# A change to a kernel

A Trainium2 kernel in raw Bass. Each change is traced through the code before it is run; then its result is given, and at the end why.

## The inputs

From the reference program:

~~~python
kernel_name = 'mk_conv_seq_d2_conv_nchw128_r2_251faa'
~~~

The reference program's inputs, by name, type and shape:

~~~text
x: float32 [8, 64, 64, 64]
L0_conv_k_td: float32 [9, 64, 64]
L0_conv_k_dt: float32 [9, 64, 64]
L0_conv_k_lr: float32 [9, 64, 64]
L0_conv_k_rl: float32 [9, 64, 64]
L1_conv_w_fc1: float32 [16, 64]
L1_conv_ln1_w: float32 [16]
L1_conv_ln1_b: float32 [16]
L1_conv_w_fc2: float32 [1600, 16]
L1_conv_ln2_w: float32 [64]
L1_conv_ln2_b: float32 [64]
L1_conv_w_expand: float32 [256, 64]
L1_conv_w_shrink: float32 [64, 256]
L1_conv_grn_gamma: float32 [256]
L1_conv_grn_beta: float32 [256]
~~~

## The kernel

This version passes the check below. Parts that the changes do not touch are left out, as marked.

~~~python
import math
from contextlib import ExitStack
import concourse.bass as bass
from concourse import mybir
F32 = mybir.dt.float32
F32R = mybir.dt.float32r
BF16 = mybir.dt.bfloat16
ALU = mybir.AluOpType
ACT = mybir.ActivationFunctionType
AX = mybir.AxisListType
P = 128
B, C, H, W = 8, 64, 64, 64
TAPS = 9
REACH = 2
OFFSETS = 2 * REACH + 1
WP, HP = W // 2, H // 2
PADDED = WP + 2 * REACH
LINE = B * WP
UNROLL = 12
ROWS_A_LOAD = 4
SLOTS = 4
STAGES = 3
LOADS = H // ROWS_A_LOAD
BG = B // 2
K = 5
KD = 3
CR, CE = C // 4, 4 * C
HALVES = CE // P
EPS = 1e-6
T_GROUP = P // CR
T_GROUPS = -(-K * K // T_GROUP)
UNITS = 2 * B
ROWS = HP // 2
UCOLS = ROWS * W
CROWS = ROWS // 2
COLS = CROWS * W
SUBS = 2
STAT_COLS = UCOLS // 4 // SUBS
XW, XJ = W + K - 1, HP + 2
PE_TAPS = [(1, s) for s in range(K)]
DVE_TAPS = [("cross", 0), ("cross", 1), ("cross", 3), ("cross", 4), ("up", 0), ("up", 4), ("down", 0), ("down", 4),
            ("cross", 2)]
MIDDLE = [("down", 2), ("up", 2)]
ACT_TAPS = [MIDDLE + [("up", 1), ("down", 1)], MIDDLE[::-1] + [("up", 1), ("down", 1)]]
POOL_TAPS = [("up", 3), ("down", 3)]
def build(nc, x, k_td, k_dt, k_lr, k_rl, fc1, ln1_w, ln1_b, fc2, ln2_w, ln2_b,
          expand, shrink, gamma, beta, out):
    with ExitStack() as ctx:
        ctx.enter_context(nc.allow_non_contiguous_dma(reason="small parameters and rows of images"))
        psum = ctx.enter_context(nc.psum_tensor("psum", [P, 8, 512], F32))
        bank = [psum[:, i, :] for i in range(8)]
        def sb(name, shape, dt=F32):
            return ctx.enter_context(nc.sbuf_tensor(name, shape, dt))
        kept = dict(
# ... lines 55 to 57 left out
            centre=sb("centre", [P, 2, C]),
            line_sum=sb("line_sum", [P, B, HP]),
            pick=sb("pick", [P, 32 + 2 * SUBS - 2]),
            mean_ce=sb("mean_ce", [P, 1]),
            fc1_t=sb("fc1_t", [P, CR]),
            ln1_wb=sb("ln1_wb", [B, 2, CR]),
            fc2_t=sb("fc2_t", [P, T_GROUPS, P]),
            own_t=sb("own_t", [P, T_GROUP]),
            expand_t=sb("expand_t", [P, HALVES, P]),
            shrink_t=sb("shrink_t", [P, HALVES, C]),
            ln2=sb("ln2", [P, 2]),
            gamma=sb("gamma", [P, HALVES]),
            beta=sb("beta", [P, HALVES]),
            spread=sb("spread", [P, 4 * SUBS, P]),
        )
        scans(nc, bank, kept, x, (k_td, k_dt, k_lr, k_rl), fc1, ln1_w, ln1_b, fc2, ln2_w, ln2_b,
              expand, shrink, gamma, beta)
        block_two(nc, psum, kept, out)
def scans(nc, bank, kept, x, kernels, fc1, ln1_w, ln1_b, fc2, ln2_w, ln2_b,
          expand, shrink, gamma, beta):
    ident = kept["ident"]
    x_flat = kept["x"][:, :, :, :].rearrange("p b j w -> p b (j w)")
    by_w = x_flat.rearrange("p b (h i) -> p b h i", i=WP)
    line_ps, prep_ps = bank[0:SLOTS], bank[SLOTS:8]
    with ExitStack() as ctx:
        def sb(name, shape, dt=F32):
            return ctx.enter_context(nc.sbuf_tensor(name, shape, dt))
        def sem(name):
            return ctx.enter_context(nc.semaphore(name))
        by_h = sb("by_h", [P, B, W, HP])
        stage = sb("stage", [P, STAGES, BG, ROWS_A_LOAD, W])
        taps = sb("taps", [P, 4, OFFSETS, 2, C])
        taps_hi = sb("taps_hi", [P, 4, OFFSETS, P], F32R)
# ... lines 91 to 121 left out
        N_PARAMS = 15
# ... lines 123 to 142 left out
        def row_of(s, k):
            return k if s % 2 == 0 else k * -1 + (counts[s] - 1)
        def line_of(s, k):
            return line(s, row_of(s, k))
        block = ctx.enter_context(nc.Block())
        @block.sync
        def _(sp):
            def load(n):
                for g in range(2):
                    sp.dma_start(
                        stage[C * g:C * g + C, n % STAGES, :, :, :].rearrange("c b h w -> c b (h w)"),
                        x[BG * g:BG * g + BG, :, ROWS_A_LOAD * n:ROWS_A_LOAD * (n + 1), :]
                        .rearrange("b c h w -> c b (h w)")).then_inc(x_loaded[n % STAGES], 16)
            def load_taps(s):
                k = kernels[s].rearrange("t i o -> i t o")
                for pi in range(2):
                    for po in range(2):
                        lo = pi - po
                        d0 = 1 if lo < 0 else 0
                        n = OFFSETS - abs(lo)
                        t0 = lo + 2 * d0
                        sp.dma_start(taps[C * pi:C * pi + C, s, d0:d0 + n, po, :],
                                     k[:, t0:t0 + 2 * n - 1:2, :]).then_inc(taps_loaded[s], 16)
            load(0)
            sp.wait_ge(taps_zero, 1)
            load_taps(0)
            load(1)
            load_taps(1)
            load(2)
            for s in range(2, 4):
                load_taps(s)
            sp.dma_start(fc1_in[:, 0, :], fc1).then_inc(params, 16)
            sp.dma_start(fc1_in[:, 1, :], fc1).then_inc(params, 16)
            for h in range(2):
                sp.dma_start(fc2_in[C * h:C * h + C, :],
                             fc2.rearrange("(c t) r -> c (t r)", t=K * K)).then_inc(params, 16)
                sp.dma_start(expand_in[:, :, h, :],
                             expand.rearrange("(m o) c -> o m c", m=HALVES)).then_inc(params, 16)
                sp.dma_start(ln2[C * h:C * h + C, 0:1],
                             ln2_w.rearrange("(c a) -> c a", a=1)).then_inc(params, 16)
                sp.dma_start(ln2[C * h:C * h + C, 1:2],
                             ln2_b.rearrange("(c a) -> c a", a=1)).then_inc(params, 16)
            sp.dma_start(shrink_in[:, :], shrink).then_inc(params, 16)
            sp.dma_start(kept["gamma"][:, :], gamma.rearrange("(m o) -> o m", m=HALVES)).then_inc(params, 16)
            sp.dma_start(kept["beta"][:, :], beta.rearrange("(m o) -> o m", m=HALVES)).then_inc(params, 16)
            for i, v in enumerate((ln1_w, ln1_b)):
                sp.dma_start(kept["ln1_wb"][:, i, :],
                             v.rearrange("(a r) -> a r", a=1).to_broadcast([B, CR])).then_inc(params, 16)
            for n in range(STAGES, LOADS):
                sp.wait_ge(x_spread, 4 * (n - STAGES + 1))
                load(n)
        @block.gpsimd
        def _(pool):
            pool.memset(ident[:, :], 0.0).then_inc(ident_zero, 1)
            pool.wait_ge(ident_zero, 1)
            pool.affine_select(out=ident[:, :], in_=ident[:, :], compare_op=ALU.not_equal, fill=1.0,
                               base=0, pattern=[[-1, P]], channel_multiplier=1).then_inc(ident_ready, 1)
            pool.memset(kept["pick"][:, :], 0.0)
            pool.memset(kept["mean_ce"][:, :], 1.0 / CE)
            pool.memset(kept["centre"][:, :, :], 0.0).then_inc(consts, 1)
            own = kept["own_t"][:, :]
            pool.memset(own, 1.0).then_inc(mask_step, 1)
            pool.wait_ge(mask_step, 1)
            pool.affine_select(out=own, in_=own, compare_op=ALU.is_ge, fill=0.0, base=0,
                               pattern=[[-CR, T_GROUP]], channel_multiplier=1).then_inc(mask_step, 1)
            pool.wait_ge(mask_step, 2)
            pool.affine_select(out=own, in_=own, compare_op=ALU.is_ge, fill=0.0, base=CR - 1,
                               pattern=[[CR, T_GROUP]], channel_multiplier=-1).then_inc(mask_step, 1)
            def step(s, k, slot):
                n = first[s] + k
                x_line = line_of(s, k)
                pool.wait_ge(high_ready, n + 1)
                pool.tensor_tensor(rest[:, slot % 2, :].rearrange("p (b i) -> p b i", b=B), x_line,
                                   line_hi[:, (slot + 1) % SLOTS, :, REACH:REACH + WP].bitcast(F32),
                                   ALU.subtract).then_inc(rest_ready, 1)
            def add_line(n, last_line):
                pool.wait_ge(line_done, n)
                pool.wait_ge(summed, n - first[3])
                pool.tensor_tensor(line_sum, line_sum, last_line, ALU.add).then_inc(summed, 1)
            def step_and_sum(s, k, slot):
                step(s, k, slot)
                if not isinstance(k, int) or k > 0:
                    add_line(first[s] + k, kept_line(s, k * -1 + counts[s]))
            for s in range(3):
                run(pool, s, step)
            line_sum = kept["line_sum"][:, :, :]
            pool.wait_ge(line_done, first[3])
            pool.tensor_copy(line_sum, line(3, W - 1)).then_inc(summed, 1)
            run(pool, 3, step_and_sum)
            add_line(first[3] + counts[3], kept_line(3, 0))
        @block.scalar
        def _(act):
# ... lines 235 to 246 left out
            def turn(r, j, hp, count):
                if count is not None:
                    act.wait_ge(line_done, count)
                for p in range(2):
# ... lines 251 to 255 left out
                    src = (by_w[C * p:C * p + C, :, r, :] if isinstance(r, int) else
                           by_w[C * p:C * p + C, :, bass.ds(r, 1), :].rearrange("c b a i -> c b (a i)"))
                    act.activation(dst, src, ACT.Copy).then_inc(turned, 1)
            def split_taps(s):
                act.wait_ge(taps_loaded[s], 64)
# ... lines 261 to 274 left out
            def turn_line(i, u):
                turn(i * -UNROLL + (H - u), i * (-UNROLL // 2) + (H - u) // 2, (H - u) % 2,
                     first[1] + u - 1 + UNROLL * i)
# ... lines 278 to 308 left out
            def split_low(s):
                dve.tensor_tensor(taps_lo[:, s, :, :], taps[:, s, :, :, :].rearrange("p d o c -> p d (o c)"),
                                  taps_hi[:, s, :, :].bitcast(F32), ALU.subtract).then_inc(taps_ready, 1)
# ... lines 312 to 385 left out
        def _(pe):
            def main_product(s, k, slot):
                n = first[s] + k
                if not isinstance(n, int) or n > 0:
                    pe.wait_ge(high_ready, n)
                for d in range(OFFSETS):
                    mm = pe.matmul(line_ps[slot][:, 0:LINE], taps_hi[:, s, d, :],
                                   line_hi[:, slot, :, d:d + WP], start=(d == 0), stop=(d == OFFSETS - 1))
                mm.then_inc(main_done, 1)
            def low_products(s, k, slot):
                n = first[s] + k
                for d in range(OFFSETS):
                    pe.matmul(line_ps[slot][:, 0:LINE], taps_lo[:, s, d, :],
                              line_hi[:, slot, :, d:d + WP], start=False, stop=False,
                              skip_group_check=True)
                if not isinstance(n, int) or n > 0:
                    pe.wait_ge(low_ready, n)
                for d in range(OFFSETS):
                    mm = pe.matmul(line_ps[slot][:, 0:LINE], taps_hi[:, s, d, :],
                                   line_lo[:, slot, :, d:d + WP], start=False, stop=(d == OFFSETS - 1),
                                   skip_group_check=True)
                mm.then_inc(low_done, 1)
            def step(s, k, slot):
                main_product(s, k + 1, (slot + 1) % SLOTS)
                low_products(s, k, slot)
            def scan(s):
                main_product(s, 0, first[s] % SLOTS)
                for k in range(head[s] - 1):
                    step(s, k, (first[s] + k) % SLOTS)
                with pe.Fori(0, counts[s] // UNROLL) as i:
                    for u in range(UNROLL):
                        step(s, UNROLL * i + (head[s] - 1 + u), (first[s] + head[s] - 1 + u) % SLOTS)
                pe.wait_ge(high_ready, first[s] + counts[s])
                low_products(s, counts[s] - 1, (first[s] + counts[s] - 1) % SLOTS)
            def prepare():
                pe.wait_ge(params, 16 * N_PARAMS)
                pe.wait_ge(ident_ready, 1)
                for m in range(HALVES):
                    pe.transpose(prep_ps[0][:, m * P:(m + 1) * P],
                                 expand_in[:, m, :, :].rearrange("o a c -> o (a c)"), ident[:, :])
                for m in range(HALVES):
                    pe.transpose(prep_ps[1][:, m * C:(m + 1) * C], shrink_in[:, m * P:(m + 1) * P], ident[0:C, 0:C])
                pe.transpose(prep_ps[1][:, HALVES * C:HALVES * C + CR], fc1_in[:, :, :].rearrange("r a c -> r (a c)"),
                             ident[0:CR, 0:CR])
                for g in range(T_GROUPS):
                    n = min(P, K * K * CR - g * P)
                    mm = pe.transpose(prep_ps[2][0:n, g * P:(g + 1) * P], fc2_in[:, g * P:g * P + n], ident[:, :])
                mm.then_inc(prep_mm, 1)
            pe.wait_ge(line_zero, 1)
            pe.wait_ge(taps_ready, 1)
            scan(0)
            pe.wait_ge(taps_ready, 2)
            scan(1)
            prepare()
            pe.wait_ge(taps_ready, 3)
            pe.wait_ge(line_zero, 2)
            scan(2)
            pe.wait_ge(taps_ready, 4)
            scan(3)
def block_two(nc, psum, kept, out):
# ... lines 446 to 448 left out
    with ExitStack() as ctx:
        def sb(name, shape, dt=F32):
            return ctx.enter_context(nc.sbuf_tensor(name, shape, dt))
        def sem(name):
            return ctx.enter_context(nc.semaphore(name))
        N_DVE, N_ACT, N_POOL = len(DVE_TAPS), len(ACT_TAPS[0]), len(POOL_TAPS)
        PART_STEPS = N_ACT - 1 + N_POOL
        VAR_STEPS = 2
        WIDE = 3
        RESP_STEPS = 5
        x_hi = sb("x_hi", [P, 2, ROWS, XW], F32R)
        x_lo = sb("x_lo", [P, 2, ROWS, XW], F32R)
        dyn_hi = sb("dyn_hi", [P, 2, len(PE_TAPS), 2, C], F32R)
        dyn_lo = sb("dyn_lo", [P, 2, len(PE_TAPS), 2, C], F32R)
        crossed = sb("crossed", [P, 2, ROWS, W])
        prod = sb("prod", [P, N_ACT - 1, ROWS, W])
        own = sb("own", [P, ROWS, W])
        part = sb("part", [P, 2, ROWS, W])
        inner = sb("inner", [P, 2, ROWS, W])
        squares = sb("squares", [P, UCOLS])
        mean_sq = sb("mean_sq", [P, STAT_COLS])
        var = sb("var", [P, STAT_COLS])
        std = sb("std", [P, STAT_COLS])
        rstd = sb("rstd", [P, STAT_COLS])
        normed = sb("normed", [P, 2, COLS])
        wide = sb("wide", [P, HALVES, 2, WIDE, UCOLS])
        energy = sb("energy", [P, HALVES, 2])
        resp = sb("resp", [P, 6, HALVES])
        shrink_now = sb("shrink_now", [P, HALVES, C])
        expand_w = sb("expand_w", [P, HALVES, P])
# ... lines 479 to 513 left out
        squared = sem("squared")
        stats_done = sem("stats_done")
        mean_squared = sem("mean_squared")
        var_step = sem("var_step")
        std_ready = sem("std_ready")
        rstd_ready = sem("rstd_ready")
        wide_done = sem("wide_done")
        normed_ready = sem("normed_ready")
        exp_done = sem("exp_done")
        gelu_done = sem("gelu_done")
        energy_ready = sem("energy_ready")
        energy_summed = sem("energy_summed")
        resp_root = sem("resp_root")
        resp_step = sem("resp_step")
        resp_mean = sem("resp_mean")
        out_done = sem("out_done")
        finished = sem("finished")
        stored = sem("stored")
        SLOTS_RUN = range(-1, UNITS + 3)
        def place(u, kind, col):
            b, h = u // 2, u % 2
            dw = col - 2
            w0, w1 = max(0, -dw), min(W, W - dw)
            j0, j1 = ROWS * h, ROWS * (h + 1)
            if kind == "up":
                lo = max(j0, 1)
                return (x[:, b, lo - 1:j1 - 1, w0 + dw:w1 + dw], slice(lo - j0, ROWS), slice(w0, w1),
                        tap_all[:, col, b:b + 1])
            if kind == "down":
                hi = min(j1, HP - 1)
                return (x[:, b, j0 + 1:hi + 1, w0 + dw:w1 + dw], slice(0, hi - j0), slice(w0, w1),
                        tap_all[:, (K - 1) * K + col, b:b + 1])
            return crossed[:, h, :, w0 + dw:w1 + dw], slice(0, ROWS), slice(w0, w1), tap_cross[:, col, b:b + 1]
        block = ctx.enter_context(nc.Block())
        @block.sync
        def _(sp):
            o = out.rearrange("b c (j p) w -> b p c j w", p=2)
            def cross(u):
                b, h = u // 2, u % 2
                if u >= 2:
                    sp.wait_ge(tap_step, N_DVE * (u - 1))
                lo, hi = max(ROWS * h - 1, 0), min(ROWS * (h + 1) + 1, HP)
                sp.dma_start(crossed[0:C, h, ROWS - (ROWS * (h + 1) - 1 - lo):ROWS, :],
                             x[C:P, b, lo:ROWS * (h + 1) - 1, :]).then_inc(crossed_loaded[h], 16)
                sp.dma_start(crossed[C:P, h, 0:hi - ROWS * h - 1, :],
                             x[0:C, b, ROWS * h + 1:hi, :]).then_inc(crossed_loaded[h], 16)
            def store(u):
                b, j = u // 2, ROWS * (u % 2)
                sp.wait_ge(finished, 2 * (u + 1))
                for p in range(2):
                    sp.dma_start(o[b, p][:, j:j + ROWS, :], x[C * p:C * p + C, b, j:j + ROWS, :]).then_inc(stored, 16)
            cross(0)
            for s in SLOTS_RUN:
                if s + 2 < UNITS:
                    cross(s + 2)
                if s >= 3:
                    store(s - 3)
            sp.wait_ge(stored, 32 * UNITS)
        @block.gpsimd
        def _(pool):
            for t in (x_hi, x_lo):
                for w in (0, W + 2):
                    pool.memset(t[:, :, :, w:w + 2].bitcast(F32), 0.0)
            pool.memset(eps_col[:, :], EPS).then_inc(pads, 1)
            def split_low(u):
                pool.wait_ge(conv_done, 2 * (u - 1))
                pool.wait_ge(xhi_ready, u + 1)
                pool.tensor_tensor(x_lo[:, u % 2, :, 2:2 + W], x[:, u // 2, ROWS * (u % 2):ROWS * (u % 2 + 1), :],
                                   x_hi[:, u % 2, :, 2:2 + W].bitcast(F32), ALU.subtract).then_inc(xlo_ready, 1)
            def add_part(u, rows, cols, other):
                dst = part[:, u % 2, rows, cols]
                pool.tensor_tensor(dst, dst, other, ALU.add).then_inc(part_step, 1)
            def add_product(u, n):
                _, rows, cols, _ = place(u, *ACT_TAPS[u % 2][n])
                pool.wait_ge(prod_ready, N_ACT * u + n + 1)
                pool.wait_ge(part_step, PART_STEPS * u + n - 1)
                add_part(u, rows, cols, prod[:, n - 1, rows, cols])
            def own_tap(u, n):
                src, rows, cols, weight = place(u, *POOL_TAPS[n])
                step = PART_STEPS * u + N_ACT - 1 + n
                pool.wait_ge(part_step, step)
                pool.tensor_scalar(own[:, rows, cols], src, weight, None, ALU.mult).then_inc(own_step, 1)
                pool.wait_ge(own_step, N_POOL * u + n + 1)
                add_part(u, rows, cols, own[:, rows, cols])
            def add_inner(u):
                pool.wait_ge(part_step, PART_STEPS * (u + 1))
                pool.wait_ge(tap_step, N_DVE * (u + 1))
                dst = inner[:, u % 2, :, :]
                pool.tensor_tensor(dst, dst, part[:, u % 2, :, :], ALU.add).then_inc(inner_ready, 1)
            pool.wait_ge(taps_known, 1)
            for u in range(UNITS):
                for n in range(1, N_ACT):
                    add_product(u, n)
                if u + 2 < UNITS:
                    split_low(u + 2)
                for n in range(N_POOL):
                    own_tap(u, n)
                add_inner(u)
        @block.scalar
        def _(act):
            def split_high(u):
                if u >= 2:
                    act.wait_ge(conv_done, 2 * (u - 1))
                act.activation(x_hi[:, u % 2, :, 2:2 + W], x[:, u // 2, ROWS * (u % 2):ROWS * (u % 2 + 1), :],
                               ACT.Copy).then_inc(xhi_ready, 1)
            def product(u, n):
                src, rows, cols, weight = place(u, *ACT_TAPS[u % 2][n])
                if n == 0:
                    if u >= 2:
                        act.wait_ge(inner_ready, u - 1)
                    dst = part[:, u % 2, rows, cols]
                else:
                    if u >= 1:
                        act.wait_ge(part_step, PART_STEPS * (u - 1) + n)
                    dst = prod[:, n - 1, rows, cols]
                act.activation(dst, src, ACT.Copy, scale=weight).then_inc(prod_ready, 1)
            def square(u):
                act.wait_ge(inner_ready, u + 1)
                if u > 0:
                    act.wait_ge(stats_done, u)
                if u > 1:
                    act.wait_ge(energy_ready, 2 * (u - 1))
                act.activation(squares[:, :], inner[:, u % 2, :, :].rearrange("p j w -> p (j w)"),
                               ACT.Square).then_inc(squared, 1)
            def square_mean(u):
                act.wait_ge(stats_done, u + 1)
                act.activation(mean_sq[:, :], stat_ps[:, 0:STAT_COLS], ACT.Square).then_inc(mean_squared, 1)
            def root(u):
                act.wait_ge(var_step, VAR_STEPS * (u + 1))
                if u > 0:
                    act.wait_ge(rstd_ready, u)
                act.activation(std[:, :], var[:, :], ACT.Sqrt, bias=eps_col[:, :]).then_inc(std_ready, 1)
            def root_energy(b):
                act.wait_ge(energy_summed, b + 1)
                if b > 0:
                    act.wait_ge(resp_step, RESP_STEPS * b)
                act.activation(resp[:, 1, :], resp[:, 0, :], ACT.Sqrt).then_inc(resp_root, 1)
            def gelu(u, c, m):
                act.wait_ge(exp_done, 2 * (2 * u + c) + m + 1)
                if m == 0 and u >= WIDE:
                    act.wait_ge(out_done, 2 * (u - WIDE) + c + 1)
                act.activation(wide[:, m, :, u % WIDE, c * COLS:(c + 1) * COLS], exp_ps[:, :, :],
                               ACT.Gelu, bias=expand_bias[:, m:m + 1]).then_inc(gelu_done, 1)
            def add_squares(u, m):
                b, h = u // 2, u % 2
                act.wait_ge(gelu_done, 4 * (u + 1))
                if h == 0 and b > 0:
                    act.wait_ge(energy_summed, b)
                if u + m > 0:
                    act.wait_ge(energy_ready, 2 * u + m)
                if m == 0 and u + 1 < UNITS:
                    act.wait_ge(stats_done, u + 2)
                act.activation(squares[:, :].bitcast(BF16).rearrange("p (a n) -> p a n", a=2),
                               wide[:, m, :, u % WIDE, :], ACT.Square,
                               accum_out=energy[:, m, h:h + 1]).then_inc(energy_ready, 1)
            split_high(0)
            split_high(1)
            act.wait_ge(weights_mm, 1)
            act.activation(expand_w[:, :, :], exp_ps[:, 0, 0:HALVES * P].rearrange("p (m o) -> p m o", m=HALVES), ACT.Copy)
            act.activation(expand_bias[:, :], exp_ps[:, 1, 0:HALVES], ACT.Copy)
            act.activation(out_bias[:, :], exp_ps[:, 1, HALVES:HALVES + 1], ACT.Copy).then_inc(weights_ready, 1)
            act.wait_ge(pads, 1)
            act.wait_ge(hid_var, 1)
            act.activation(hid_stat[:, 2:3], hid_stat[:, 1:2], ACT.Sqrt, bias=eps_col[0:B, :],
                           scale=1.0 / CR).then_inc(hid_sd, 1)
            act.wait_ge(taps_known, 1)
            for s in SLOTS_RUN:
                w, v = s - 1, s - 3
                def products(lo, hi):
                    if s + 1 < UNITS:
                        for n in range(lo, min(hi, N_ACT)):
                            product(s + 1, n)
                if w in range(UNITS):
                    square(w)
                if 2 <= s + 2 < UNITS:
                    split_high(s + 2)
                products(0, 1)
                if w in range(UNITS):
                    square_mean(w)
                    root(w)
                if w - 1 in range(UNITS):
                    add_squares(w - 1, 0)
                    add_squares(w - 1, 1)
                if v >= 0 and v % 2 == 0:
                    root_energy(v // 2)
                for i in range(4):
                    if w in range(UNITS):
                        gelu(w, i // 2, i % 2)
                    products(i + 1, i + 2)
        @block.vector
        def _(dve):
            n_chain = [0]
            def link(ins):
                n_chain[0] += 1
                ins.then_inc(chain, 1)
                dve.wait_ge(chain, n_chain[0])
            def split_low(u):
                dve.wait_ge(xhi_ready, u + 1)
                dve.tensor_tensor(x_lo[:, u, :, 2:2 + W], x[:, 0, ROWS * u:ROWS * (u + 1), :],
                                  x_hi[:, u, :, 2:2 + W].bitcast(F32), ALU.subtract).then_inc(xlo_first, 1)
            def make_dyn(b):
                shape = [P, 2 * len(PE_TAPS), C]
                diagonal = kept["ident_half"][:, :].rearrange("p (a c) -> p a c", a=1).to_broadcast(shape)
                if b >= 2:
                    dve.wait_ge(conv_done, 4 * (b - 1))
                for t, full in ((tap_hi, dyn_hi), (tap_lo, dyn_lo)):
                    t = t[:, b, :, :].bitcast(F32).rearrange("p t (o a) -> p (t o) a", a=1).to_broadcast(shape)
                    last = dve.tensor_tensor(full[:, b % 2, :, :, :].rearrange("p t o c -> p (t o) c"),
                                             diagonal, t, ALU.mult)
                last.then_inc(dyn_ready, 1)
            def take_tap(u, i):
                src, rows, cols, weight = place(u, *DVE_TAPS[i])
                if i == 0:
                    dve.wait_ge(conv_done, 2 * (u + 1))
                    dve.wait_ge(crossed_loaded[u % 2], 32 * (u // 2 + 1))
                else:
                    dve.wait_ge(tap_step, N_DVE * u + i)
                if i == N_DVE - 1 and u >= 2:
                    dve.wait_ge(normed_ready, 2 * (u - 1))
                here = acc[:, u % 2, rows, cols]
                dst = inner[:, u % 2, :, :] if i == N_DVE - 1 else here
                dve.scalar_tensor_tensor(out=dst, in0=src, scalar=weight, in1=here, op0=ALU.mult,
                                         op1=ALU.add).then_inc(tap_step, 1)
            def make_var(u):
                dve.wait_ge(mean_squared, u + 1)
                if u > 0:
                    dve.wait_ge(std_ready, u)
                squares_mean = stat_ps[:, STAT_COLS:2 * STAT_COLS]
                dve.tensor_tensor(var[:, :], squares_mean, mean_sq[:, :], ALU.subtract).then_inc(var_step, 1)
                dve.wait_ge(var_step, VAR_STEPS * u + 1)
                dve.scalar_tensor_tensor(out=var[:, :], in0=var[:, :], scalar=0.0, in1=squares_mean, op0=ALU.max,
                                         op1=ALU.min).then_inc(var_step, 1)
            def make_rstd(u):
                dve.wait_ge(std_ready, u + 1)
                if u > 0:
                    dve.wait_ge(wide_done, 2 * u)
                dve.reciprocal(rstd[:, :], std[:, :]).then_inc(rstd_ready, 1)
            def norm(u, c):
                k = 2 * u + c
                dve.wait_ge(wide_done, k + 1)
                if k >= 2:
                    dve.wait_ge(exp_done, 2 * k - 2)
                dve.tensor_tensor(normed[:, c, :],
                                  inner[:, u % 2, c * CROWS:(c + 1) * CROWS, :].rearrange("p j w -> p (j w)"),
                                  stat_ps[:, :], ALU.mult).then_inc(normed_ready, 1)
            def sum_energy(b):
                dve.wait_ge(energy_ready, 4 * (b + 1))
                dve.tensor_reduce(resp[:, 0, :], energy[:, :, :], AX.X, ALU.add).then_inc(energy_summed, 1)
            def respond(b):
                n = RESP_STEPS * b
                dve.wait_ge(resp_mean, b + 1)
                dve.tensor_scalar(resp[:, 2, 0:1], out_ps[:, 0:1], EPS, None, ALU.add).then_inc(resp_step, 1)
                dve.wait_ge(resp_step, n + 1)
                dve.reciprocal(resp[:, 3, 0:1], resp[:, 2, 0:1]).then_inc(resp_step, 1)
                dve.wait_ge(resp_step, n + 2)
                dve.scalar_tensor_tensor(out=resp[:, 4, :], in0=resp[:, 1, :], scalar=resp[:, 3, 0:1],
                                         in1=kept["gamma"][:, :], op0=ALU.mult, op1=ALU.mult).then_inc(resp_step, 1)
                dve.wait_ge(resp_step, n + 3)
                dve.tensor_scalar(resp[:, 5, :], resp[:, 4, :], 1.0, None, ALU.add).then_inc(resp_step, 1)
                dve.wait_ge(resp_step, n + 4)
                shape = [P, HALVES, C]
                dve.tensor_tensor(shrink_now[:, :, :], kept["shrink_t"][:, :, :],
                                  resp[:, 5, :].rearrange("p (m a) -> p m a", a=1).to_broadcast(shape),
                                  ALU.mult).then_inc(resp_step, 1)
            def finish(u, c):
                k = 2 * u + c
                b, j = u // 2, ROWS * (u % 2) + CROWS * c
                dve.wait_ge(out_done, k + 1)
                here = x[:, b, j:j + CROWS, :].rearrange("p j w -> p (j w)")
                dve.scalar_tensor_tensor(out=here, in0=out_ps[:, :], scalar=out_bias[:, :], in1=here,
                                         op0=ALU.add, op1=ALU.add).then_inc(finished, 1)
            dve.tensor_reduce(pooled[:, :], kept["line_sum"][:, :, :], AX.X, ALU.add).then_inc(pooled_ready, 1)
            dve.memset(crossed[0:C, 0, 0, :], 0.0)
            link(dve.memset(crossed[C:P, 1, ROWS - 1, :], 0.0))
            dve.wait_ge(pool_mm, 1)
            link(dve.tensor_reduce(hid_stat[:, 0:1], out_ps[0:B, 0:CR], AX.X, ALU.add))
# ... lines 790 to 794 left out
            dve.wait_ge(hid_sd, 1)
            link(dve.reciprocal(hid_stat[:, 3:4], hid_stat[:, 2:3]))
            link(dve.scalar_tensor_tensor(out=hid[:, 2, :], in0=hid[:, 0, :], scalar=hid_stat[:, 3:4],
                                          in1=kept["ln1_wb"][:, 0, :], op0=ALU.mult, op1=ALU.mult))
# ... lines 799 to 818 left out
            link(dve.tensor_tensor(tap_lo[:, :, :, :], tap[:, :, :, :], tap_hi[:, :, :, :].bitcast(F32), ALU.subtract))
            make_dyn(0)
            dve.tensor_copy(tap_cross[0:C, :, :], tap_all[0:C, K:2 * K, :])
            link(dve.tensor_copy(tap_cross[C:P, :, :], tap_all[C:P, 3 * K:4 * K, :]))
            dve.sem_inc(taps_known, 1)
            for s in SLOTS_RUN:
                w, v = s - 1, s - 3
                responds = v >= 0 and v % 2 == 0
                taken = [0]
                def take(n):
                    if s in range(UNITS):
                        for i in range(taken[0], min(taken[0] + n, N_DVE)):
                            take_tap(s, i)
                    taken[0] += n
                take(2)
                if w in range(UNITS):
                    make_var(w)
                take(2)
                if w in range(UNITS):
                    make_rstd(w)
                if responds:
                    sum_energy(v // 2)
                if s % 2 == 0 and (s + 2) // 2 < B:
                    make_dyn((s + 2) // 2)
                take(1)
                if w in range(UNITS):
                    norm(w, 0)
                if responds:
                    respond(v // 2)
                take(1)
                if v >= 0:
                    finish(v, 0)
                take(1)
                if w in range(UNITS):
                    norm(w, 1)
                take(1)
                if v >= 0:
                    finish(v, 1)
                take(N_DVE)
        @block.tensor
        def _(pe):
            for m in range(HALVES):
                pe.matmul(exp_ps[:, 0, m * P:(m + 1) * P], kept["centre"][:, :, :].rearrange("p o c -> p (o c)"),
                          kept["expand_t"][:, m, :], start=True, stop=True)
            for m in range(HALVES):
                pe.matmul(exp_ps[:, 1, m:m + 1], kept["expand_t"][0:C, m, :], kept["ln2"][0:C, 1:2], start=True, stop=True)
            for hp in range(2):
                for m in range(HALVES):
# ... lines 867 to 869 left out
            pe.wait_ge(pooled_ready, 1)
            pe.matmul(out_ps[0:B, 0:CR], pooled[:, :], kept["fc1_t"][:, :], start=True, stop=True).then_inc(pool_mm, 1)
            pe.wait_ge(hid_ready, 1)
            pe.matmul(out_ps[:, 2 * CR:2 * CR + B],
                      hid_each[:, :, :].rearrange("b t r -> b (t r)"),
                      kept["ident"][0:B, 0:B], start=True, stop=True).then_inc(pool_mm, 1)
            pe.wait_ge(own_ready, 1)
            for g in range(T_GROUPS):
                n = min(T_GROUP, K * K - T_GROUP * g)
                mm = pe.matmul(stat_ps[:, g * T_GROUP * B:(g * T_GROUP + n) * B], kept["fc2_t"][0:n * CR, g, :],
                               hid_own[0:n * CR, 0:n, :].rearrange("k t b -> k (t b)"), start=True, stop=True)
            mm.then_inc(pool_mm, 1)
            PIECES = 3
            def convolve(u, piece):
                b = u // 2
                c, piece = divmod(piece, PIECES)
                if piece == 0 and c == 0:
                    if u >= 2:
                        pe.wait_ge(tap_step, N_DVE * (u - 1))
                        pe.wait_ge(xlo_ready, u - 1)
                    else:
                        pe.wait_ge(pads, 1)
                        pe.wait_ge(xlo_first, u + 1)
                    if u % 2 == 0:
                        pe.wait_ge(dyn_ready, b + 1)
                products = [(n, part) for n in range(len(PE_TAPS)) for part in range(3)]
                per = len(products) // PIECES
                for n, part in products[per * piece:per * (piece + 1)]:
                    _, col = PE_TAPS[n]
                    weight, image = ((dyn_hi, x_hi), (dyn_hi, x_lo), (dyn_lo, x_hi))[part]
                    mm = pe.matmul(conv_ps[:, 2 * (u % 2) + c, :], weight[:, b % 2, n, :, :].rearrange("p o c -> p (o c)"),
                                   image[:, u % 2, CROWS * c:CROWS * (c + 1), col:col + W],
                                   start=((n, part) == products[0]), stop=((n, part) == products[-1]))
                if piece == PIECES - 1:
                    mm.then_inc(conv_done, 1)
            def statistics(u):
                pe.wait_ge(squared, u + 1)
                if u > 0:
                    pe.wait_ge(normed_ready, 2 * u)
                flat = inner[:, u % 2, :, :].rearrange("p j w -> p (j w)")
                for n, image in enumerate((flat, squares)):
                    for k in range(SUBS):
                        for g in range(4):
                            at = (g * SUBS + k) * STAT_COLS
                            mm = pe.matmul(stat_ps[32 * g:32 * g + 32, n * STAT_COLS:(n + 1) * STAT_COLS],
                                           kept["pick"][:, 2 * (SUBS - 1 - k):2 * (SUBS - 1 - k) + 32],
                                           image[:, at:at + STAT_COLS], start=(k == 0), stop=(k == SUBS - 1))
                mm.then_inc(stats_done, 1)
            def widen(u, c):
                pe.wait_ge(rstd_ready, u + 1)
                if c > 0:
                    pe.wait_ge(normed_ready, 2 * u + c)
                per = 2 * SUBS
                for g in range(per):
                    mm = pe.matmul(stat_ps[:, g * STAT_COLS:(g + 1) * STAT_COLS], kept["spread"][:, per * c + g, :],
                                   rstd[:, :], start=True, stop=True)
                mm.then_inc(wide_done, 1)
            def expand(u, c, m):
                e = 2 * (2 * u + c) + m
                if m == 0:
                    pe.wait_ge(normed_ready, 2 * u + c + 1)
                if e > 0:
                    pe.wait_ge(gelu_done, e)
                else:
                    pe.wait_ge(weights_ready, 1)
                for hp in range(2):
                    half = slice(C * hp, C * hp + C)
                    mm = pe.matmul(exp_ps[:, hp, :], expand_w[half, m, :], normed[half, c, :], start=True, stop=True)
                mm.then_inc(exp_done, 1)
            def respond(b):
                pe.wait_ge(resp_root, b + 1)
                if b > 0:
                    pe.wait_ge(finished, 4 * b)
                for m in range(HALVES):
                    mm = pe.matmul(out_ps[:, 0:1], kept["mean_ce"][:, :].to_broadcast([P, P]), resp[:, 1, m:m + 1],
                                   start=(m == 0), stop=(m == HALVES - 1))
                mm.then_inc(resp_mean, 1)
            def shrink(u, c):
                k = 2 * u + c
                b, q = k // 4, k % 4
                if q == 0:
                    pe.wait_ge(resp_step, RESP_STEPS * (b + 1))
                else:
                    pe.wait_ge(finished, k)
                for m in range(HALVES):
                    for hp in range(2):
                        mm = pe.matmul(out_ps[C * hp:C * hp + C, :], shrink_now[:, m, :],
                                       wide[:, m, hp, u % WIDE, c * COLS:(c + 1) * COLS],
                                       start=(m == 0), stop=(m == HALVES - 1))
                mm.then_inc(out_done, 1)
            for s in SLOTS_RUN:
                u, w, v = s + 1, s - 1, s - 3
                def conv(piece):
                    if u < UNITS:
                        convolve(u, piece)
                def at_w(stage, *which):
                    if w in range(UNITS):
                        stage(w, *which)
                def at_v(stage, *which):
                    if v >= 0:
                        stage(v, *which)
                conv(0)
                at_w(statistics)
                conv(1)
                conv(2)
                conv(3)
                if v >= 0 and v % 2 == 0:
                    respond(v // 2)
                at_w(widen, 0)
                at_v(shrink, 0)
                at_w(expand, 0, 0)
                at_w(widen, 1)
                conv(4)
                at_w(expand, 0, 1)
                at_v(shrink, 1)
                at_w(expand, 1, 0)
                conv(5)
                at_w(expand, 1, 1)
_INS = ['x', 'L0_conv_k_td', 'L0_conv_k_dt', 'L0_conv_k_lr', 'L0_conv_k_rl', 'L1_conv_w_fc1', 'L1_conv_ln1_w',
        'L1_conv_ln1_b', 'L1_conv_w_fc2', 'L1_conv_ln2_w', 'L1_conv_ln2_b', 'L1_conv_w_expand',
        'L1_conv_w_shrink', 'L1_conv_grn_gamma', 'L1_conv_grn_beta']
_OUT = ((8, 64, 64, 64), 'float32')
def kernel(**inputs):
    import numpy as _np
# ... lines 994 to 998 left out
    for name in _INS:
        a = _np.ascontiguousarray(inputs[name])
        arrays[f"in_{name}_dram"] = a
        args.append(nc.dram_tensor(f"in_{name}_dram", a.shape, _mybir.dt.from_np(a.dtype), kind="ExternalInput").ap())
    shape, dtype = _OUT
    args.append(nc.dram_tensor("out_0_dram", shape, _mybir.dt.from_np(_np.dtype(dtype)), kind="ExternalOutput").ap())
# ... lines 1005 to 1008 left out
~~~

## The check

Each version is built for the chip and then run in the instruction-level simulator with its race detector on. The run must end, and the outputs must be finite and agree with the reference within bounds. A version can fail by a data race, a semaphore race, a deadlock, NaN or inf, wrong values, a read of memory that it has not written, or a refusal by the build. The simulator fills memory that was never written with NaN and refuses most reads of bytes that still belong to an earlier tile.

## Change 1, to the kernel above

~~~diff
--- before.py
+++ after.py
@@ -61,7 +61,6 @@
             mean_ce=sb("mean_ce", [P, 1]),
             fc1_t=sb("fc1_t", [P, CR]),
             ln1_wb=sb("ln1_wb", [B, 2, CR]),
-            fc2_t=sb("fc2_t", [P, T_GROUPS, P]),
             own_t=sb("own_t", [P, T_GROUP]),
             expand_t=sb("expand_t", [P, HALVES, P]),
             shrink_t=sb("shrink_t", [P, HALVES, C]),
@@ -70,6 +69,10 @@
             beta=sb("beta", [P, HALVES]),
             spread=sb("spread", [P, 4 * SUBS, P]),
         )
+        at = -(-nc.sbuf_base // 32) * 32
+        sb("slab", [P, ROWS * W + 8])
+        kept["fc2_t"] = nc.alloc_sbuf_tensor_at("fc2_t", [P, T_GROUPS, P], F32, offset=at)
+        kept["own"] = nc.alloc_sbuf_tensor_at("own", [P, ROWS, W], F32, offset=at)
         scans(nc, bank, kept, x, (k_td, k_dt, k_lr, k_rl), fc1, ln1_w, ln1_b, fc2, ln2_w, ln2_b,
               expand, shrink, gamma, beta)
         block_two(nc, psum, kept, out)
@@ -455,6 +458,7 @@
         PART_STEPS = N_ACT - 1 + N_POOL
         VAR_STEPS = 2
         WIDE = 3
+        INNERS = 3
         RESP_STEPS = 5
         x_hi = sb("x_hi", [P, 2, ROWS, XW], F32R)
         x_lo = sb("x_lo", [P, 2, ROWS, XW], F32R)
@@ -462,14 +466,14 @@
         dyn_lo = sb("dyn_lo", [P, 2, len(PE_TAPS), 2, C], F32R)
         crossed = sb("crossed", [P, 2, ROWS, W])
         prod = sb("prod", [P, N_ACT - 1, ROWS, W])
-        own = sb("own", [P, ROWS, W])
+        own = kept["own"]
         part = sb("part", [P, 2, ROWS, W])
-        inner = sb("inner", [P, 2, ROWS, W])
+        inner = sb("inner", [P, INNERS, ROWS, W])
         squares = sb("squares", [P, UCOLS])
         mean_sq = sb("mean_sq", [P, STAT_COLS])
         var = sb("var", [P, STAT_COLS])
         std = sb("std", [P, STAT_COLS])
-        rstd = sb("rstd", [P, STAT_COLS])
+        rstd = sb("rstd", [P, 2, STAT_COLS])
         normed = sb("normed", [P, 2, COLS])
         wide = sb("wide", [P, HALVES, 2, WIDE, UCOLS])
         energy = sb("energy", [P, HALVES, 2])
@@ -529,7 +533,7 @@
         out_done = sem("out_done")
         finished = sem("finished")
         stored = sem("stored")
-        SLOTS_RUN = range(-1, UNITS + 3)
+        SLOTS_RUN = range(-1, UNITS + 4)
         def place(u, kind, col):
             b, h = u // 2, u % 2
             dw = col - 2
@@ -566,8 +570,8 @@
             for s in SLOTS_RUN:
                 if s + 2 < UNITS:
                     cross(s + 2)
-                if s >= 3:
-                    store(s - 3)
+                if s >= 4:
+                    store(s - 4)
             sp.wait_ge(stored, 32 * UNITS)
         @block.gpsimd
         def _(pool):
@@ -598,7 +602,7 @@
             def add_inner(u):
                 pool.wait_ge(part_step, PART_STEPS * (u + 1))
                 pool.wait_ge(tap_step, N_DVE * (u + 1))
-                dst = inner[:, u % 2, :, :]
+                dst = inner[:, u % INNERS, :, :]
                 pool.tensor_tensor(dst, dst, part[:, u % 2, :, :], ALU.add).then_inc(inner_ready, 1)
             pool.wait_ge(taps_known, 1)
             for u in range(UNITS):
@@ -631,9 +635,9 @@
                 act.wait_ge(inner_ready, u + 1)
                 if u > 0:
                     act.wait_ge(stats_done, u)
-                if u > 1:
-                    act.wait_ge(energy_ready, 2 * (u - 1))
-                act.activation(squares[:, :], inner[:, u % 2, :, :].rearrange("p j w -> p (j w)"),
+                if u > 0:
+                    act.wait_ge(energy_ready, 2 * u)
+                act.activation(squares[:, :], inner[:, u % INNERS, :, :].rearrange("p j w -> p (j w)"),
                                ACT.Square).then_inc(squared, 1)
             def square_mean(u):
                 act.wait_ge(stats_done, u + 1)
@@ -661,8 +665,8 @@
                     act.wait_ge(energy_summed, b)
                 if u + m > 0:
                     act.wait_ge(energy_ready, 2 * u + m)
-                if m == 0 and u + 1 < UNITS:
-                    act.wait_ge(stats_done, u + 2)
+                if m == 0:
+                    act.wait_ge(stats_done, u + 1)
                 act.activation(squares[:, :].bitcast(BF16).rearrange("p (a n) -> p a n", a=2),
                                wide[:, m, :, u % WIDE, :], ACT.Square,
                                accum_out=energy[:, m, h:h + 1]).then_inc(energy_ready, 1)
@@ -678,28 +682,27 @@
                            scale=1.0 / CR).then_inc(hid_sd, 1)
             act.wait_ge(taps_known, 1)
             for s in SLOTS_RUN:
-                w, v = s - 1, s - 3
+                w, e, v = s - 1, s - 2, s - 4
                 def products(lo, hi):
                     if s + 1 < UNITS:
                         for n in range(lo, min(hi, N_ACT)):
                             product(s + 1, n)
+                if 2 <= s + 2 < UNITS:
+                    split_high(s + 2)
+                for i in range(4):
+                    if e in range(UNITS):
+                        gelu(e, i // 2, i % 2)
+                    products(i, i + 1)
+                products(4, N_ACT)
+                if e in range(UNITS):
+                    add_squares(e, 0)
+                    add_squares(e, 1)
                 if w in range(UNITS):
                     square(w)
-                if 2 <= s + 2 < UNITS:
-                    split_high(s + 2)
-                products(0, 1)
-                if w in range(UNITS):
                     square_mean(w)
                     root(w)
-                if w - 1 in range(UNITS):
-                    add_squares(w - 1, 0)
-                    add_squares(w - 1, 1)
-                if v >= 0 and v % 2 == 0:
-                    root_energy(v // 2)
-                for i in range(4):
-                    if w in range(UNITS):
-                        gelu(w, i // 2, i % 2)
-                    products(i + 1, i + 2)
+                if e in range(UNITS) and e % 2:
+                    root_energy(e // 2)
         @block.vector
         def _(dve):
             n_chain = [0]
@@ -728,10 +731,10 @@
                     dve.wait_ge(crossed_loaded[u % 2], 32 * (u // 2 + 1))
                 else:
                     dve.wait_ge(tap_step, N_DVE * u + i)
-                if i == N_DVE - 1 and u >= 2:
-                    dve.wait_ge(normed_ready, 2 * (u - 1))
+                if i == N_DVE - 1 and u >= INNERS:
+                    dve.wait_ge(normed_ready, 2 * (u - INNERS + 1))
                 here = acc[:, u % 2, rows, cols]
-                dst = inner[:, u % 2, :, :] if i == N_DVE - 1 else here
+                dst = inner[:, u % INNERS, :, :] if i == N_DVE - 1 else here
                 dve.scalar_tensor_tensor(out=dst, in0=src, scalar=weight, in1=here, op0=ALU.mult,
                                          op1=ALU.add).then_inc(tap_step, 1)
             def make_var(u):
@@ -745,16 +748,16 @@
                                          op1=ALU.min).then_inc(var_step, 1)
             def make_rstd(u):
                 dve.wait_ge(std_ready, u + 1)
-                if u > 0:
-                    dve.wait_ge(wide_done, 2 * u)
-                dve.reciprocal(rstd[:, :], std[:, :]).then_inc(rstd_ready, 1)
+                if u > 1:
+                    dve.wait_ge(wide_done, 2 * (u - 1))
+                dve.reciprocal(rstd[:, u % 2, :], std[:, :]).then_inc(rstd_ready, 1)
             def norm(u, c):
                 k = 2 * u + c
                 dve.wait_ge(wide_done, k + 1)
                 if k >= 2:
                     dve.wait_ge(exp_done, 2 * k - 2)
                 dve.tensor_tensor(normed[:, c, :],
-                                  inner[:, u % 2, c * CROWS:(c + 1) * CROWS, :].rearrange("p j w -> p (j w)"),
+                                  inner[:, u % INNERS, c * CROWS:(c + 1) * CROWS, :].rearrange("p j w -> p (j w)"),
                                   stat_ps[:, :], ALU.mult).then_inc(normed_ready, 1)
             def sum_energy(b):
                 dve.wait_ge(energy_ready, 4 * (b + 1))
@@ -822,39 +825,38 @@
             link(dve.tensor_copy(tap_cross[C:P, :, :], tap_all[C:P, 3 * K:4 * K, :]))
             dve.sem_inc(taps_known, 1)
             for s in SLOTS_RUN:
-                w, v = s - 1, s - 3
-                responds = v >= 0 and v % 2 == 0
+                w, e, v = s - 1, s - 2, s - 4
                 taken = [0]
                 def take(n):
                     if s in range(UNITS):
                         for i in range(taken[0], min(taken[0] + n, N_DVE)):
                             take_tap(s, i)
                     taken[0] += n
-                take(2)
-                if w in range(UNITS):
-                    make_var(w)
-                take(2)
-                if w in range(UNITS):
-                    make_rstd(w)
-                if responds:
-                    sum_energy(v // 2)
-                if s % 2 == 0 and (s + 2) // 2 < B:
-                    make_dyn((s + 2) // 2)
                 take(1)
-                if w in range(UNITS):
-                    norm(w, 0)
-                if responds:
-                    respond(v // 2)
+                if e in range(UNITS):
+                    norm(e, 0)
                 take(1)
                 if v >= 0:
                     finish(v, 0)
                 take(1)
-                if w in range(UNITS):
-                    norm(w, 1)
-                take(1)
+                if e in range(UNITS):
+                    norm(e, 1)
+                take(2)
+                if s % 2 == 0 and (s + 2) // 2 < B:
+                    make_dyn((s + 2) // 2)
                 if v >= 0:
                     finish(v, 1)
+                take(2)
+                if w in range(UNITS):
+                    make_var(w)
+                take(1)
+                if e in range(UNITS) and e % 2:
+                    sum_energy(e // 2)
+                if w in range(UNITS):
+                    make_rstd(w)
                 take(N_DVE)
+                if e in range(UNITS) and e % 2:
+                    respond(e // 2)
         @block.tensor
         def _(pe):
             for m in range(HALVES):
@@ -906,7 +908,7 @@
                 pe.wait_ge(squared, u + 1)
                 if u > 0:
                     pe.wait_ge(normed_ready, 2 * u)
-                flat = inner[:, u % 2, :, :].rearrange("p j w -> p (j w)")
+                flat = inner[:, u % INNERS, :, :].rearrange("p j w -> p (j w)")
                 for n, image in enumerate((flat, squares)):
                     for k in range(SUBS):
                         for g in range(4):
@@ -922,7 +924,7 @@
                 per = 2 * SUBS
                 for g in range(per):
                     mm = pe.matmul(stat_ps[:, g * STAT_COLS:(g + 1) * STAT_COLS], kept["spread"][:, per * c + g, :],
-                                   rstd[:, :], start=True, stop=True)
+                                   rstd[:, u % 2, :], start=True, stop=True)
                 mm.then_inc(wide_done, 1)
             def expand(u, c, m):
                 e = 2 * (2 * u + c) + m
@@ -958,33 +960,36 @@
                                        start=(m == 0), stop=(m == HALVES - 1))
                 mm.then_inc(out_done, 1)
             for s in SLOTS_RUN:
-                u, w, v = s + 1, s - 1, s - 3
+                u, w, e, v = s + 1, s - 1, s - 2, s - 4
                 def conv(piece):
                     if u < UNITS:
                         convolve(u, piece)
                 def at_w(stage, *which):
                     if w in range(UNITS):
                         stage(w, *which)
+                def at_e(stage, *which):
+                    if e in range(UNITS):
+                        stage(e, *which)
                 def at_v(stage, *which):
                     if v >= 0:
                         stage(v, *which)
+                at_e(widen, 0)
+                at_v(shrink, 0)
+                at_e(expand, 0, 0)
                 conv(0)
-                at_w(statistics)
+                at_e(expand, 0, 1)
+                at_e(widen, 1)
                 conv(1)
+                at_e(expand, 1, 0)
+                at_v(shrink, 1)
+                at_e(expand, 1, 1)
                 conv(2)
                 conv(3)
-                if v >= 0 and v % 2 == 0:
-                    respond(v // 2)
-                at_w(widen, 0)
-                at_v(shrink, 0)
-                at_w(expand, 0, 0)
-                at_w(widen, 1)
                 conv(4)
-                at_w(expand, 0, 1)
-                at_v(shrink, 1)
-                at_w(expand, 1, 0)
+                at_w(statistics)
                 conv(5)
-                at_w(expand, 1, 1)
+                if e in range(UNITS) and e % 2:
+                    respond(e // 2)
 _INS = ['x', 'L0_conv_k_td', 'L0_conv_k_dt', 'L0_conv_k_lr', 'L0_conv_k_rl', 'L1_conv_w_fc1', 'L1_conv_ln1_w',
         'L1_conv_ln1_b', 'L1_conv_w_fc2', 'L1_conv_ln2_w', 'L1_conv_ln2_b', 'L1_conv_w_expand',
         'L1_conv_w_shrink', 'L1_conv_grn_gamma', 'L1_conv_grn_beta']
~~~

### Trace

1. Hunks in order.
- `build`: `fc2_t` leaves the `kept` list. `sb("slab", [P, ROWS * W + 8])` is added, and `fc2_t` and `own` are both placed at byte `at`.
- `block_two` buffers: `INNERS = 3`; `inner` gets three slots, `rstd` two, and `own` comes from `kept`.
- `SLOTS_RUN` ends at `UNITS + 4`; `store` runs at s-4.
- Pool: `add_inner` indexes `u % INNERS`.
- ACT: `square` and `add_squares` waits change, and the slot is reordered with e = s-2, v = s-4.
- DVE: tap 8 and `make_rstd` indices and waits change, and the `norm` index; the slot is reordered.
- PE: `statistics` and `widen` indices change; the slot is reordered.

2. Slab. `ROWS * W` is 16*64 = 1024 floats, 4096 bytes, and the slab is 4128 bytes. `at` exceeds `sbuf_base` by at most 31, so `own` ends at or before base + 4127, inside the slab if the slab starts at that base. `fc2_t` is 4*128*4 = 2048 bytes and also fits. `slab` is on the outer `ctx`, so `scans` and `block_two` allocate after it.

3. Does `own` overwrite `fc2_t` too early? `fc2_t` is read by PE in the `T_GROUPS` loop, whose last matmul does `mm.then_inc(pool_mm, 1)`. Its writer is in left-out code and finds it under the same key. `own` is first written in `own_tap(0, 0)`, after Pool's `pool.wait_ge(taps_known, 1)`. DVE raises `taps_known` after building `tap_lo` and `tap_cross` from the result of that product. The wait between lies in lines 799 to 818, left out, but the taps cannot exist before the matmul. No printed line opens a race.

4. Space. Growth in `block_two` is 4096 (inner) + 512 (rstd) - 4096 (own) + 4128 - 2048 = 2592 bytes. In `scans` it is 2080.
Printed `block_two` tensors come to about 130100 bytes, x is 65536, and the other kept tensors with the slab are about 12450: near 208100. Usable SBUF is about 208 KiB, 212992 bytes. Lines 479 to 513 hold small tap and hidden tensors whose sizes are not printed, so the total cannot be formed exactly; about 4.9 KB is left for them. The visible uses (`tap_all` 800 bytes, three tap copies of a few hundred each, hidden vectors) suggest under that. This remains a small risk.

5. `inner` with three slots. Tap 8 of unit u writes slot u % 3, last used by u-3. The wait is `normed_ready >= 2 * (u - 2)`: at u = 3 that is 2, both norms of unit 0; at u = 15 it is 26, both norms of unit 12. The square and statistics of u-3 precede those norms through `squared`, `stats_done`, `rstd_ready` and `wide_done`. DVE meets the wait itself: norm(s-3, 1) sits in slot s-1. Pool, ACT, PE and DVE all index `u % INNERS`. Closed.

6. `rstd`. `make_rstd(u)` writes slot u % 2 after `wide_done >= 2*(u-1)`; both widens of u-2 give 2(u-2)+2, the same number. `widen(u)` reads after `rstd_ready >= u+1`. `std` is protected by `rstd_ready >= u` in `root`.

7. `squares`. ACT in slot s now runs `add_squares(e)` and then `square(e+1)`. Does the bf16 scratch overwrite the fp32 squares before PE reads them? `add_squares(e,0)` waits `stats_done >= e+1`, so statistics(e) has finished; PE did it in slot s-1. `square(w)` waits `energy_ready >= 2w`, which is 2e+2, both sums of e, and `stats_done >= w`. At w = 0 neither wait applies and nothing was written before. Ordered.

8. `stat_ps`. statistics(w) runs on PE after conv(4) and waits `normed_ready >= 2w`, i.e. norm(e,1). widen(e,0) waits `rstd_ready >= e+1`, which follows make_var's two reads and square_mean. widen(e,1) waits `normed_ready >= 2e+1`. Each change of engine on this bank has a wait, so the PSUM collision that the Trainium skill describes in "PSUM — Partial Sum Buffer" is not met.

9. Does slot s, a middle one such as s = 7 (e = 5, w = 6, v = 3, conv unit 8), deadlock?
- PE widen(5,0) needs rstd_ready 6, from DVE slot 6.
- shrink(3,0) has k = 6 and needs finished 6, finish(2,1) of slot 6.
- DVE tap 0 needs conv_done 16, done in PE slot 6; norm(5,0) then frees expand(5,0,0).
- conv(8) piece 0 needs tap_step 63 (units 0 to 6), xlo_ready 7 and dyn_ready 5. make_dyn(4) was in DVE slot 6, and split_low(8) is in Pool's turn 6.
- expand(5,0,1) needs gelu_done 21; ACT's first gelu follows only split_high(9), which needs conv_done 16.
- gelu(5,0,0) needs out_done 5, shrink(2,0) of slot 6.
- DVE finish(3,0) needs out_done 7, issued before expand(5,0,0); then norm(5,1) needs widen(5,1), which needs norm(5,0). shrink(3,1) needs finished 7, that finish.

The first half drains.

10. Second half of that slot. ACT product(8,0) needs inner_ready 7, and product(8,n) needs part_step 35+n from Pool's add_product(7,n), whose inputs were made in ACT slot 6. Pool's split_low(9) needs xhi_ready 10, raised first in ACT slot 7. DVE make_var(6) waits for square_mean(6), behind add_squares(5); those need only gelu(5) and stats_done 6. statistics(6) needs squared 7 and norm(5,1), both earlier. sum_energy(2) needs energy_ready 12, add_squares(5,1). make_rstd(6) needs root(6). root_energy(2) then frees PE respond(2), which also needs finished 8; finish(3,1) precedes that on DVE. DVE's respond is last. No cycle.

11. Response buffers. respond(b) writes `shrink_now` in slot 2b+3; its last readers, shrink(2b-1), precede finish(2b-1,1) through `out_done` earlier on DVE. `out_ps[:,0:1]` is written after finished 4b and read before resp_step 5(b+1), which shrink(2b,0) awaits. `energy` is rewritten in image b only after `energy_summed >= b`. `resp[:,0]` is rewritten after the previous respond, which follows the previous root.

12. `wide`. gelu(e) writes e % 3 after out_done 2(e-3)+c+1; shrink is now for e-2, so e, e-1 and e-2 are live: exactly three slots.

13. In-place x. finish(v) now comes a slot later. Readers of unit v's rows are units v-1 to v+1; norm(v+1) ran in slot v+3 and follows add_inner(v+1), the products and the crossed loads. Ordered.

14. First and last trips. At s = -1 only conv(0) and the products of unit 0 run. At s = 1 the first square and statistics run, and at s = 2 the first widen uses rstd slot 0, written in slot 1. At s = 17, e = 15 and respond(7) needs finished 28, finish(13,1) of that slot. At s = 19, v = 15 makes the last finish; store(15) needs finished 32. SP's final wait of 512 equals 16 units of 32.

15. Weighing. No printed line gives a cycle, a race or a stale slot. The riskiest new access is `own` over `fc2_t`, closed by `pool.wait_ge(taps_known, 1)`. The remaining doubt is the SBUF margin and the explicit placement by the builder. The forecast is a pass.

Verdict before the run: it passes the check (chance of passing: 84 in 100).

### Result

The version passed the check.

## Why change 1 passed

A near version deadlocked:

~~~text
DeadlockException: Deadlock detected!
simulate(): machine quiescent with 40 timeline(s) still parked — deadlock:
  core 0 I-4031: parked on SemWait { wait: SyncWait { sync_type: semaphore, id: 145, ant_name: Some("tap_step"), wait_mode: sem_ge_imm, wait_value: Some(27), wait_reg: None }, receive_overhead_ns: 0 }
  core 0 I-4191: parked on SemWait { wait: SyncWait { sync_type: semaphore, id: 145, ant_name: Some("tap_step"), wait_mode: sem_ge_imm, wait_value: Some(27), wait_reg: None }, receive_overhead_ns: 35 }
[cut]
~~~

From that version to this one:

~~~diff
--- before.py
+++ after.py
@@ -920,6 +920,4 @@
             def widen(u, c):
                 pe.wait_ge(rstd_ready, u + 1)
-                if c == 0 and u + 1 < UNITS:
-                    pe.wait_ge(var_step, VAR_STEPS * (u + 2))
                 if c > 0:
                     pe.wait_ge(normed_ready, 2 * u + c)
~~~

It could most easily have broken at `widen(e, 0)`, which now opens PE's slot. On DVE the same slot puts `norm(e, 0)` before `make_var(w)`, with w = e + 1. In the passing version `widen` with c = 0 waits only `pe.wait_ge(rstd_ready, u + 1)`, and `make_rstd(e)` raised that one slot earlier, so PE can start.

The near version adds `pe.wait_ge(var_step, VAR_STEPS * (u + 2))`. In slot 2, `widen(0, 0)` then needs var_step 4, that is `make_var(1)`. DVE reaches it only after `norm(0, 0)`, which waits wide_done 1 from that same widen. `make_var(1)` also needs `statistics(1)`, which stands behind the widen on PE. Both cycles are certain on every schedule.

DVE stops after tap 0 of unit 2, with tap_step at 18 + 1 = 19. The message shows two waits for tap_step 27. They are likely `cross(4)` on SP and `add_inner(2)` on Pool, victims of the stall; the printed part does not name the pair in the cycle.

The rule comes from the code: an in-order engine must not wait for a step that the other engine issues behind a wait on work that the first issues only after its own wait.

On a chip. No chip run of this version is shown, and a pass in the simulator leaves that open.

The trace in hindsight. The forecast was right. Steps 9 and 10 decided it: they follow the order of PE, DVE, ACT and Pool through slot 7 and take `widen(5,0)` to rstd_ready 6 from slot 6.

Two side claims are false. Step 10, "those need only gelu(5) and stats_done 6": `add_squares(5, m)` also waits energy_ready 10 and 11, raised earlier on ACT itself. Step 14, "only conv(0) and the products of unit 0 run": SP also issues `cross(1)` at s = -1. Neither alters the finding.

Step 3 rested on left-out lines for the writer of `fc2_t` and the link to `taps_known`; step 4 rested on unprinted tensors. The pass settles for this build that the space and the placed tensors are accepted.

To carry over. When stages are moved to other slots, check each wait at the head of one in-order engine's slot against the other engine's order: its producer must not stand behind a wait on what that head itself produces.
